# A change to a kernel

A Trainium2 kernel in raw Bass. Each change is traced through the code before it is run; then its result is given, and at the end why.

## The inputs

From the reference program:

~~~python
kernel_name = 'mk_vit_tower_cls_d4_tok_img1024_r4_e944b1'
~~~

The reference program's inputs, by name, type and shape:

~~~text
x: float32 [8, 256, 256, 1]
cls_tok: float32 [1, 1, 256]
L0_tok_Wa: float32 [1024, 1]
L0_tok_ba: float32 [1]
L0_tok_Wd1: float32 [3072, 3]
L0_tok_bd1: float32 [3]
L0_tok_Wd2: float32 [12288, 3]
L0_tok_bd2: float32 [3]
L0_tok_Wd3: float32 [49152, 3]
L0_tok_bd3: float32 [3]
L0_attn_Wk: float32 [64, 256]
L0_attn_Wv: float32 [64, 256]
L0_attn_Wq: float32 [64, 256]
L0_attn_Wg: float32 [1, 256]
L0_attn_bg: float32 [1]
L0_attn_Wo: float32 [256, 64]
L0_ffn_norm_scale: float32 [256]
L0_ffn_w_router: float32 [8, 256]
L0_ffn_w_up: float32 [8, 1024, 256]
L0_ffn_w_down: float32 [8, 256, 512]
L1_attn_Wq_down: float32 [256, 1024]
L1_attn_Wk_down: float32 [256, 1024]
L1_attn_Wv_down: float32 [256, 1024]
L1_attn_Wq_up_c: float32 [64, 8]
L1_attn_Wq_up_e: float32 [64, 8]
L1_attn_Wk_up_c: float32 [64, 8]
L1_attn_Wk_up_e: float32 [64, 8]
L1_attn_Wv_up: float32 [64, 16]
L1_attn_Wc: float32 [256, 256]
L1_ffn_w_router: float32 [16, 256]
L1_ffn_gate_up_proj: float32 [16, 256, 1024]
L1_ffn_down_proj: float32 [16, 512, 256]
L1_ffn_w_gate: float32 [512, 256]
L1_ffn_w_up: float32 [512, 256]
L1_ffn_w_down: float32 [256, 512]
L2_attn_Win_f: float32 [1024, 256]
L2_attn_convw_f: float32 [512, 4]
L2_attn_convb_f: float32 [512]
L2_attn_Wx_f: float32 [80, 512]
L2_attn_Wdt_f: float32 [512, 16]
L2_attn_bdt_f: float32 [512]
L2_attn_Alog_f: float32 [512, 32]
L2_attn_Dp_f: float32 [512]
L2_attn_Wout_f: float32 [256, 512]
L2_attn_ln_g_f: float32 [256]
L2_attn_ln_b_f: float32 [256]
L2_attn_Win_b: float32 [1024, 256]
L2_attn_convw_b: float32 [512, 4]
L2_attn_convb_b: float32 [512]
L2_attn_Wx_b: float32 [80, 512]
L2_attn_Wdt_b: float32 [512, 16]
L2_attn_bdt_b: float32 [512]
L2_attn_Alog_b: float32 [512, 32]
L2_attn_Dp_b: float32 [512]
L2_attn_Wout_b: float32 [256, 512]
L2_attn_ln_g_b: float32 [256]
L2_attn_ln_b_b: float32 [256]
L2_attn_Wfuse: float32 [256, 512]
L2_attn_bfuse: float32 [256]
L2_ffn_gate_w: float32 [8, 256]
L2_ffn_down_w: float32 [8, 64, 256]
L2_ffn_down_b: float32 [8, 64]
L2_ffn_up_w: float32 [8, 256, 64]
L2_ffn_up_b: float32 [8, 256]
L3_attn_W_Q: float32 [256, 256]
L3_attn_W_K: float32 [256, 256]
L3_attn_W_V: float32 [256, 256]
L3_attn_W_K_prime: float32 [256, 256]
L3_attn_W_O: float32 [256, 256]
L3_attn_alpha: float32 []
L3_ffn_router_w: float32 [32, 256]
L3_ffn_router_b: float32 [32]
L3_ffn_weights1: float32 [32, 256, 64]
L3_ffn_bias1: float32 [32, 64]
L3_ffn_weights2: float32 [32, 64, 256]
L3_ffn_bias2: float32 [32, 256]
~~~

## The kernel

This version passes the check below. Parts that the changes do not touch are left out, as marked.

~~~python
from contextlib import ExitStack
import numpy as np
import concourse.bass as bass
from concourse import mybir
F32 = mybir.dt.float32
BF16 = mybir.dt.bfloat16
U32 = mybir.dt.uint32
ALU = mybir.AluOpType
ACT = mybir.ActivationFunctionType
AX = mybir.AxisListType.X
P = 128
B = 8
D = 256
C = D // P
IMG = 256
T = IMG + 1
TP = 3 * P
BANK = 512
# ... lines 19 to 24 left out
def signal(nc, ctx, name):
    return ctx.enter_context(nc.semaphore(name))
# ... lines 27 to 43 left out
    k.sems = ExitStack()
    k.dve_link, k.act_link, k.pool_link, k.ln_free, k.ln_mean, k.ln_var, k.ln_sqd, k.ln_cent, k.ln_std, k.ln_log, k.ffn_out = k.shared = [
        signal(nc, k.sems, name + "_" + n) for n in SHARED]
def close_section(k, sems):
    if k.old is not None:
        k.old.close()
    k.old, k.stale = k.sems, [*sems, *k.shared]
# ... lines 51 to 75 left out
def section_tokens(nc, k, img, wa, wd, tok_b):
    rows = [IMG >> l for l in range(4)]
    cols = [8 >> l for l in range(4)]
    BB = 2
    G = 32
    open_section(nc, k, "tokens")
    with ExitStack() as ctx:
        sb = lambda name, shape: ctx.enter_context(nc.sbuf_tensor("tok_" + name, shape, F32))
# ... lines 84 to 216 left out
def layer_norm(nc, k, block, first=0):
    sq, rstd, ps = [k.ln_sq, k.ln_cen], k.ln_rstd, k.ln_ps
    def tensor(pe, use=None):
        def mean(i):
# ... lines 221 to 278 left out
def section_memory(nc, k, wqv, wk, wg, bg, wo):
    M = 64
# ... lines 281 to 284 left out
    with ExitStack() as ctx:
        sb = lambda name, shape: ctx.enter_context(nc.sbuf_tensor("mem_" + name, shape, F32))
        ps = lambda name, shape: ctx.enter_context(nc.psum_tensor("mem_" + name, shape, F32))
# ... lines 288 to 469 left out
U = B * G
RING, NB, NE = 3, 6, 4
# ... lines 472 to 510 left out
def section_attention(nc, k, tag, causal, scale, con, w_q, w_k, w_v, w_o, fold=None, rope=None, w_k2=None, alpha=None, normed=0):
    A = 2 if w_k2 is not None else 1
    QS = 2 if rope else 1
# ... lines 514 to 516 left out
    with ExitStack() as ctx:
        sb = lambda name, shape, dt=F32: ctx.enter_context(nc.sbuf_tensor(tag + "_" + name, shape, dt))
        ps = lambda name, shape: ctx.enter_context(nc.psum_tensor(tag + "_" + name, shape, F32))
        wq, wk = sb("wq", [P, QS, C, G * P]), sb("wk", [P, A, C, G * P])
# ... lines 521 to 529 left out
        pl = sb("pl", [HEADS, 2, A, 256])
# ... lines 531 to 546 left out
        free = [signal(nc, k.sems, tag + "_free%d" % n) for n in range(RING)]
# ... lines 548 to 563 left out
        with nc.Block() as block:
# ... lines 565 to 624 left out
            def _(pe):
# ... lines 626 to 672 left out
                def scores(u, a, jp):
                    row, col = 0 <= u + 1 < U, 0 <= u < U
# ... lines 675 to 727 left out
                def values(u, a):
                    i, g = u // G, u % G
                    ua = u * A + a
                    if ua >= 2:
                        pe.wait_ge(s["os_in"], ua - 1)
                    dst = po[:, ua % 2]
                    if A == 2:
                        read_out(pe, "lk", u)
                        pe.wait_ge(s["vl_in"], i + 1)
                        nc.tensor.matmul(dst[:, 0:256], vlb[:, i % 2, g].rearrange("p j w -> p (j w)"), pl[:, u % 2, a, :], start=True, stop=False)
                    read_out(pe, "v", i)
                    read_out(pe, "s2", u, a, 1)
                    read_out(pe, "s2", u, a, 0)
                    for t in range(2):
                        for jp in (1, 0):
                            e = (ua * 2 + 1 - jp) % NE
                            for o in range(2):
                                j = 2 * jp + o
                                q0 = t * P if causal else 0
                                ins = nc.tensor.matmul(dst[32 * j:32 * j + 32, q0:256], va[:, i % 2, t, g * J4 + j, :], ex[:, e, o, t * 256:t * 256 + 256 - q0],
                                                       start=(A == 1 and t == 0), stop=(t == 1))
                    ins.then_inc(s["av_done"], 1)
# ... lines 750 to 819 left out
            def _(act):
# ... lines 821 to 851 left out
                def invert(u):
                    done(act, "d", u)
                    if u >= 2:
                        act.wait_ge(s["og_in"], u - 1)
                    r = rc[:, u % 2].rearrange("p a t -> p (a t)")
                    nc.scalar.activation(r, bank("d", u)[:, 0, 0:A * 256], ACT.Ln).then_inc(s["log_in"], 1)
                    act.wait_ge(s["log_in"], u + 1)
                    released(nc.scalar.activation(r, r, ACT.Exp, scale=-1.0), "d", u)
# ... lines 860 to 1035 left out
def section_mamba(nc, k, con, dirs, bfuse, normed=0):
# ... lines 1037 to 1039 left out
    with ExitStack() as ctx:
        sb = lambda name, shape, dt=F32: ctx.enter_context(nc.sbuf_tensor("ssm_" + name, shape, dt))
        ps = lambda name, shape: ctx.enter_context(nc.psum_tensor("ssm_" + name, shape, F32))
# ... lines 1043 to 1065 left out
        py = ps("py", [P, 2, BANK])
# ... lines 1067 to 1073 left out
        SUB = 4 * NCH
# ... lines 1075 to 1091 left out
            def link(ins):
                n[0] += 1
                assert n[0] <= per
                ins.then_inc(sem, 1)
                eng.wait_ge(sem, u * per + n[0])
            return link
        with nc.Block() as block:
# ... lines 1099 to 1152 left out
                    def link(ins, w):
                        n[0] += w
                        ins.then_inc(s["soft_link"], w)
                        pool.wait_ge(s["soft_link"], u * 3 * DJ + n[0])
# ... lines 1157 to 1383 left out
            def _(act):
# ... lines 1385 to 1464 left out
                def body(u, v, d, before, after):
                    for n in range(NCH):
# ... lines 1467 to 1476 left out
                        for m in range(4):
                            free = Turn(u, SUB, 4)(4 * (n - 1) + m + 1) if n or before is not None else None
# ... lines 1479 to 1540 left out
            def _(dve):
# ... lines 1542 to 1551 left out
                nc.vector.tensor_tensor(w_out[:], w_out[:], w_mid[:].unsqueeze(3).broadcast_to([P, 2, DJ, D]), ALU.subtract).then_inc(s["w_ready"], 1)
# ... lines 1553 to 1563 left out
                def out_last(u):
                    dve.wait_ge(s["sum_l"], u + 1)
                    nc.vector.tensor_reduce(y_l[:, 0, :], t_l[:], AX, ALU.add).then_inc(s["y_last"], 1)
                def scale(u):
                    dve.wait_ge(s["std"], u + 1)
                    nc.vector.tensor_tensor(k.ln_cen[:], k.ln_cen[:], pm[:, 1, 0:T].unsqueeze(1).broadcast_to([P, C, T]), ALU.mult).then_inc(s["scaled"], 1)
# ... lines 1570 to 1578 left out
                def product(u, v, p):
# ... lines 1580 to 1584 left out
                    nc.vector.tensor_tensor(b2, b2, dtu2[:, v, j:j + 1, 0:L].broadcast_to([P, 2, L]), ALU.mult).then_inc(s["b_set"], 1)
# ... lines 1586 to 1620 left out
def section_adapters(nc, k, w_g, w_d, b_d, w_u, b_u):
    E, BN = 8, 64
    HC = E * BN // P
    open_section(nc, k, "adapters")
    with ExitStack() as ctx:
        sb = lambda name, shape, dt=F32: ctx.enter_context(nc.sbuf_tensor("ada_" + name, shape, dt))
        ps = lambda name, shape: ctx.enter_context(nc.psum_tensor("ada_" + name, shape, F32))
        wg, wd, wu = sb("wg", [P, C, E]), sb("wd", [P, C, E * BN]), sb("wu", [P, HC, D])
        bd, bu = sb("bd", [P, HC]), sb("bu", [P, C, E])
        iota = sb("iota", [P, E])
# ... lines 1631 to 1639 left out
        pl = ps("pl", [P, BANK])
        ph = ps("ph", [P, 2, 2, BANK])
        py = k.ln_ps
        s = {n: signal(nc, k.sems, "ada_" + n) for n in "w_in pooled logits sm_in sm_out diag_set spread gates_set h_done h_act h_scaled y_done y_out".split()}
        ln_tensor, ln_scalar, ln_vector = layer_norm(nc, k, None)
        with nc.Block() as block:
# ... lines 1646 to 1651 left out
            def _(pe):
# ... lines 1653 to 1677 left out
                nc.tensor.matmul(pl[:, 0:B * E], k.ones[0:B, 0:P], diag[:].rearrange("p b e -> p (b e)"), start=True, stop=True).then_inc(s["spread"], 1)
# ... lines 1679 to 1699 left out
            def _(dve):
# ... lines 1701 to 1705 left out
                def scale(i):
# ... lines 1707 to 1719 left out
                nc.vector.tensor_scalar(lg[:], pl[0:B, 0:E], st[:, 0:1], None, ALU.subtract).then_inc(s["sm_in"], 1)
# ... lines 1721 to 1736 left out
                nc.vector.tensor_tensor(diag[:], wt[:].unsqueeze(1).broadcast_to([B, B, E]), k.ident[0:B, 0:B].unsqueeze(2).broadcast_to([B, B, E]), ALU.mult).then_inc(s["diag_set"], 1)
# ... lines 1738 to 1753 left out
NTOK = B * T
NCK = -(-NTOK // P)
def chunk_width(m):
    return min(P, NTOK - m * P)
NTOK = B * T
NCK = -(-NTOK // P)
def chunk_width(m):
    return min(P, NTOK - m * P)
def section_sparse(nc, k, tag, E, top, w_router, w_up, w_down, b_router=None, scale=None, shared=False, ahead=0):
    K = 2 if top == "softmax2" else 1
    rms = top == "softmax2"
    glu = top != "one"
# ... lines 1766 to 1772 stand in the diff
    with ExitStack() as ctx:
# ... lines 1774 to 1784 stand in the diff
        hotb = sb("hotb", [P, E, NCK], BF16)
        mx, st, gt = sb("mx", [P, 2, NCK]), sb("st", [P, NCK]), sb("gt", [P, 3, NCK])
# ... lines 1787 to 1793 stand in the diff
        tok = sb("tok", [P, NCK, 2 * E + D])
        rstd = sb("rstd", [P, 2, 1 + rms, T])
        if rms:
            xn, eps2 = sb("xn", [P, 2, C, T]), sb("eps2", [P, 1])
        xr, xt = sb("xr", [P, XR, D]), sb("xt", [P, 2, C, P])
        if glu:
            up, down = sb("up", [P, WR, C, 2 * HID]), sb("down", [P, WR, J, D])
            act_g, hid, ht = sb("actg", [P, HID]), sb("hid", [P, 2, HID]), sb("ht", [P, J, P])
# ... lines 1802 to 1823 stand in the diff
        chunks_of = [[m for m in range(NCK) if (m * P + chunk_width(m) - 1) // T == i] for i in range(B)]
        n_r = 3 + (1 if rms else 0) + (1 if top == "one" else 0)
        flat = lambda ap: ap.rearrange("p c b t -> p c (b t)")
        xf, hf = flat(k.x[:]), flat(k.h[:])
        per_chunk = lambda ap: ap.unsqueeze(2).broadcast_to([P, NCK, E])
        per_expert = lambda ap: ap.unsqueeze(1).broadcast_to([P, NCK, E])
        turned_view = lambda ap: ap.rearrange("p e m -> p m e")
# ... lines 1831 to 1836 stand in the diff
            return pu[:, 0, v, 0:EH * NCK] if EH < E else pz[:, 1, 0:E * NCK]
        with nc.Block() as block:
            @block.sync
            def _(sp):
                sp.dma_start(w_r[:], w_router).then_inc(s["r_in"], 16)
                sp.dma_start(iota[:], k.iota.partition_broadcast(P)).then_inc(s["r_in"], 16)
                sp.dma_start(tri_f[:], k.tri).then_inc(s["r_in"], 16)
                if rms:
                    sp.dma_start(sc[:], scale).then_inc(s["r_in"], 16)
                if top == "one":
                    sp.dma_start(rb[:], b_router.partition_broadcast(P)).then_inc(s["r_in"], 16)
# ... lines 1848 to 1855 stand in the diff
                    if b >= WR:
                        sp.wait_ge(s["y_ps"], b - WR + 1)
                    if shared and b == WR - 1:
                        sp.wait_ge(s["sh_out"], B)
                    e = sp.value_load(eb[0:1, b:b + 1], min_val=0, max_val=E - 1)
                    if glu:
                        sp.dma_start(up[:, v], w_up[bass.ds(e, 1)].rearrange("o p c f -> p (o c) f")).then_inc(wsem[v], 16)
# ... lines 1863 to 1903 stand in the diff
                    if i >= 2:
                        pe.wait_ge(s["cent"], i - 1)
                    for c in range(C):
                        ins = nc.tensor.matmul(pu[:, i % 2, 0, 0:T], k.mean[:], k.h[:, c, i % B, :], start=(c == 0), stop=(c == C - 1))
                    ins.then_inc(s["mean"], 1)
                def variance(i):
                    pe.wait_ge(s["sqd"], i + 1)
                    if i >= 2:
                        pe.wait_ge(s["log"], i - 1)
                    for c in range(C):
                        ins = nc.tensor.matmul(pu[:, i % 2, 1, 0:T], k.mean[:], sq[i % 2][:, c, :], start=(c == 0), stop=(c == C - 1))
                    ins.then_inc(s["var"], 1)
                def turn_and_route(i):
                    if i == 0:
                        pe.wait_ge(s["rw_set"], 1)
                    for m in chunks_of[i]:
                        w = chunk_width(m)
                        at = slice(m * P, m * P + w)
                        pe.wait_ge(s["free"], i + 1)
                        if m >= 2:
                            pe.wait_ge(s["tok_out"], m - 1)
                        for c in range(C):
                            ins = nc.tensor.matmul(pl[0:w, m % 2, c * (E + P):(c + 1) * (E + P)], xf[:, c, at], rw[:, c, :], start=True, stop=True)
                        ins.then_inc(s["turned"], 1)
# ... lines 1928 to 1959 left out
                if shared:
                    pe.wait_ge(s["s_in"], 32)
                    pe.wait_ge(s["tok_out"], NCK)
                    for i in range(2):
                        shared_image(i)
                pe.wait_ge(s["hot_in"], 1)
                for v, (lo, hi) in enumerate(halves):
                    h2 = hotb[:, lo:hi, :].rearrange("p e m -> p (e m)")
# ... lines 1968 to 1977 stand in the diff
                    pe.wait_ge(xsem[b % XR], 16 * (b // XR + 1))
                    if b >= XB:
                        pe.wait_ge(s["xt_in"], b - XB + 1)
                    for c in range(C):
                        ins = nc.tensor.transpose(px(b)[:, c * P:c * P + P], xr[:, b % XR, c * P:c * P + P], k.ident[:])
                    ins.then_inc(s["xt_ps"], 1)
                def widen(b, g):
                    if g or not glu:
                        pe.wait_ge(s["xt_in"], b + 1)
                        pe.wait_ge(wsem[b % WR], (32 if glu else 16) * (b // WR + 1))
                        if b >= 2:
                            pe.wait_ge(s["hid_in"], b - 1)
# ... lines 1990 to 1994 left out
                    ins.then_inc(s["up_done"], 1)
                def turn_hidden(b):
                    pe.wait_ge(s["hid_in"], b + 1)
                    if b:
                        pe.wait_ge(s["ht_in"], b)
                    for j in range(J):
                        ins = nc.tensor.transpose(pz[:, 0, j * P:j * P + P], hid[:, b % 2, j * P:j * P + P], k.ident[:])
                    ins.then_inc(s["ht_ps"], 1)
                def narrow(b):
                    pe.wait_ge(s["ht_in"] if glu else s["hid_in"], b + 1)
                    if b:
                        pe.wait_ge(s["y_in"], b)
# ... lines 2007 to 2011 left out
                    ins.then_inc(s["y_ps"], 1)
                for b in range(XB):
                    turn_rows(b)
                for b in range(NBLK + 1):
                    if b < NBLK:
                        widen(b, 1)
                    if glu:
                        if b:
                            turn_hidden(b - 1)
                        if b < NBLK:
                            widen(b, 0)
                    if b + XB < NBLK:
                        turn_rows(b + XB)
                    if b:
                        narrow(b - 1)
# ... lines 2027 to 2043 stand in the diff
                    if m - 3 in ends:
                        variance(B + ends[m - 3])
            @block.scalar
            def _(act):
                act.preload_act_table_set("natural_log_exp_and_others")
                def square(i):
                    act.wait_ge(s["cent"], i + 1)
                    if i >= 2:
                        act.wait_ge(s["var"], i - 1)
                    nc.scalar.activation(sq[i % 2][:], k.x[:, :, i % B, :], ACT.Square).then_inc(s["sqd"], 1)
                def root(i):
                    act.wait_ge(s["var"], i + 1)
                    if i >= 2:
                        act.wait_ge(s["free"], i - 1)
                    if rms and i < B:
                        nc.scalar.activation(rstd[:, i % 2, 1], pu[:, i % 2, 1, 0:T], ACT.Ln, bias=eps2[:, 0:1], scale=1.0 + 1e-6)
                    nc.scalar.activation(rstd[:, i % 2, 0], pu[:, i % 2, 1, 0:T], ACT.Ln, bias=k.eps[:, 0:1]).then_inc(s["log"], 1)
                    act.wait_ge(s["log"], i + 1)
                    r = rstd[:, i % 2] if i < B else rstd[:, i % 2, 0]
                    nc.scalar.activation(r, r, ACT.Exp, scale=-0.5).then_inc(s["std"], 1)
                def take_tokens(i):
                    for m in chunks_of[i]:
                        w = chunk_width(m)
                        act.wait_ge(s["turned"], m + 1)
                        nc.scalar.copy(tok[0:w, m, :], pl[0:w, m % 2, 0:2 * E + D]).then_inc(s["tok_out"], 1)
# ... lines 2069 to 2077 left out
                if glu:
                    act.wait_ge(s["gate_in"], 1)
                    nc.scalar.activation(gt[:, 2, :], gt[:, 2, :], ACT.Exp).then_inc(s["exp_in"], 1)
                if top == "sigmoid1":
                    act.wait_ge(s["gate_set"], 1)
                    act.wait_ge(s["tok_out"], NCK)
                    for m in range(NCK):
                        w = chunk_width(m)
                        nc.scalar.activation(tok[0:w, m, rows], tok[0:w, m, rows], ACT.Copy, scale=gt[0:w, 0, m:m + 1]).then_inc(s["tok_set"], 1)
# ... lines 2087 to 2092 stand in the diff
                        if n >= 2:
                            act.wait_ge(s["sh_hid"], n - 1)
                        nc.scalar.activation(sg[:, n % 2, :], pu[:, n % 2, 1, 0:T], ACT.Silu).then_inc(s["sh_act"], 1)
                def take_rows(b):
                    act.wait_ge(s["xt_ps"], b + 1)
                    if b >= 2:
                        act.wait_ge(s["up_done"], 2 * (b - 1))
                    nc.scalar.copy(xt[:, b % 2].rearrange("p c t -> p (c t)"), px(b)[:, 0:D]).then_inc(s["xt_in"], 1)
                def activate(b):
                    if glu:
                        act.wait_ge(s["up_done"], 2 * b + 1)
                        if b:
                            act.wait_ge(s["hid_in"], b)
                        nc.scalar.activation(act_g[:], pu[:, b % 2, 1, :], ACT.Silu).then_inc(s["g_act"], 1)
                    else:
                        act.wait_ge(s["up_done"], b + 1)
                        if b >= 2:
                            act.wait_ge(s["y_ps"], b - 1)
                        nc.scalar.activation(ht[0:64, b % 2, :], pu[0:64, b % 2, 0, 0:P], ACT.Relu, bias=wt[0:64, b % WR, 128 + D:129 + D]).then_inc(s["hid_in"], 1)
                def take_result(b):
                    act.wait_ge(s["y_ps"], b + 1)
# ... lines 2114 to 2121 stand in the diff
                    if b < NBLK:
                        activate(b)
                    if glu and b + 1 < NBLK:
                        take_rows(b + 1)
                    if b:
                        take_result(b - 1)
                if ahead:
                    act.preload_act_table_set("natural_log_exp_and_others")
                for i in range(ahead + 1):
                    if i < ahead:
                        square(B + i)
                    if i:
                        root(B + i - 1)
# ... lines 2135 to 2141 stand in the diff
                link(nc.vector.memset(lg[:, NCK - 1, :], 0.0))
                nc.vector.memset(keep[:, :, 0:1], 0.0)
                nc.vector.memset(valid[:, NCK - 1:NCK], 0.0)
                if not glu:
# ... lines 2146 to 2148 left out
                def center(i):
                    dve.wait_ge(s["mean"], i + 1)
                    nc.vector.tensor_tensor(k.x[:, :, i % B, :], k.h[:, :, i % B, :], pu[:, i % 2, 0, 0:T].unsqueeze(1).broadcast_to([P, C, T]), ALU.subtract).then_inc(s["cent"], 1)
                def normalize(i):
                    dve.wait_ge(s["std"], i + 1)
                    xb = k.x[:, :, i % B, :]
                    by = lambda g: rstd[:, i % 2, g].unsqueeze(1).broadcast_to([P, C, T])
                    if rms and i < B:
                        if i >= 2:
                            dve.wait_ge(s["skipped"], i - 1)
                        nc.vector.tensor_tensor(xn[:, i % 2], xb, by(0), ALU.mult).then_inc(s["xn_set"], 1)
                        dve.wait_ge(s["xn_set"], i + 1)
# ... lines 2161 to 2164 left out
                    ins.then_inc(s["free"], 1)
                center(0)
                center(1)
                dve.wait_ge(s["r_in"], 16 * n_r)
                nc.vector.tensor_copy(tri[:], tri_f[:])
# ... lines 2170 to 2175 stand in the diff
                ins.then_inc(s["rw_set"], 1)
                for i in range(B):
                    if 0 < i < B - 1:
                        center(i + 1)
                    normalize(i)
                dve.wait_ge(s["tok_out"], NCK)
                wl = chunk_width(NCK - 1)
                for part in ((slice(0, P), slice(0, NCK - 1)), (slice(0, wl), slice(NCK - 1, NCK))):
# ... lines 2184 to 2195 left out
                if K == 2:
                    nc.vector.tensor_tensor(gt[:, 2, :], mx[:, 1, :], mx[:, 0, :], ALU.subtract).then_inc(s["gate_in"], 1)
                    link(nc.vector.tensor_tensor(wk[:], hot[:, 0], hot[:, 1], ALU.add))
                    nc.vector.tensor_tensor(turned_view(hotb[:]), wk[:], per_chunk(valid[:]), ALU.mult).then_inc(s["hot_in"], 1)
                else:
                    if glu:
                        nc.vector.tensor_scalar(gt[:, 2, :], mx[:, 0, :], -1.0, None, ALU.mult).then_inc(s["gate_in"], 1)
                    nc.vector.tensor_tensor(turned_view(hotb[:]), hot[:, 0], per_chunk(valid[:]), ALU.mult).then_inc(s["hot_in"], 1)
                if glu:
                    dve.wait_ge(s["exp_in"], 1)
                    link(nc.vector.tensor_scalar(gt[:, 0, :], gt[:, 2, :], 1.0, None, ALU.add))
# ... lines 2207 to 2215 stand in the diff
                def shared_add(i):
                    dve.wait_ge(s["sh_out"], i + 1)
                    nc.vector.tensor_tensor(k.h[:, :, i, :], k.h[:, :, i, :], pl[:, :, 0:T], ALU.add).then_inc(s["sh_add"], 1)
# ... lines 2219 to 2225 left out
                dve.wait_ge(s["ranked"], 1)
# ... lines 2227 to 2233 left out
                link(nc.vector.tensor_reduce(eb_f[:], ebc[:], AX, ALU.add))
                link(nc.vector.tensor_scalar(eb[:], eb_f[:], float(E - 1), None, ALU.min))
                link(nc.vector.tensor_tensor(nb[:], binc[:], nb[:], ALU.subtract))
                for v, (lo, hi) in enumerate(halves):
                    grid = lambda ap: ap.rearrange("p (e m) -> p e m", m=NCK)
                    link(nc.vector.tensor_tensor(pos[:, lo:hi, :], inc[:, lo:hi, :], grid(total_ps(v)), ALU.subtract))
                    link(nc.vector.tensor_tensor(pos[:, lo:hi, :], pos[:, lo:hi, :], grid(rank_ps(v)), ALU.add))
# ... lines 2241 to 2251 stand in the diff
                    if b >= 2:
                        dve.wait_ge(s["ht_ps"], b - 1)
                    nc.vector.tensor_tensor(hid[:, b % 2, :], pu[:, b % 2, 0, :], act_g[:], ALU.mult).then_inc(s["hid_in"], 1)
                def take_hidden(b):
                    dve.wait_ge(s["ht_ps"], b + 1)
                    if b:
                        dve.wait_ge(s["y_ps"], b)
                    nc.vector.tensor_copy(ht[:].rearrange("p j t -> p (j t)"), pz[:, 0, :]).then_inc(s["ht_in"], 1)
                def take_rows(b):
                    dve.wait_ge(s["xt_ps"], b + 1)
                    if b >= 2:
                        dve.wait_ge(s["up_done"], b - 1)
                    nc.vector.tensor_copy(xt[:, b % 2].rearrange("p c t -> p (c t)"), px(b)[:, 0:D]).then_inc(s["xt_in"], 1)
# ... lines 2265 to 2267 left out
                if glu:
                    for b in range(NBLK + 1):
                        if b:
                            take_hidden(b - 1)
                        if b < NBLK:
                            multiply(b)
                if rms:
# ... lines 2275 to 2290 stand in the diff
                    if m - 1 in ends:
                        center(B + ends[m - 1])
                    if m - 4 in ends:
                        normalize(B + ends[m - 4])
# ... lines 2295 to 2301 stand in the diff
        k = Kit()
        k.const_set, k.loads, k.stored, k.passed = [signal(nc, ctx, name) for name in ("const_set", "loads", "stored", "passed")]
        k.old, k.stale = None, []
# ... lines 2305 to 2309 left out
        k.mean = sb("mean", [P, P])
        k.ident = sb("ident", [P, P])
# ... lines 2312 to 2315 left out
        k.iota, k.tri, k.ctx = a["iota"], a["tri"], ctx
# ... lines 2317 to 2347 left out
def kmajor(w):
    K, M = w.shape
    return np.ascontiguousarray(w.reshape(K // P, P, M).transpose(1, 0, 2))
def kmajors(w):
    E, K, M = w.shape
    return np.ascontiguousarray(w.reshape(E, K // P, P, M).transpose(0, 2, 1, 3))
def pad_rows(w):
    M = w.shape[1]
    q = w.reshape(G, J4, DH, M)
    return np.concatenate([q, np.zeros_like(q)], axis=2).reshape(G, P, M).transpose(1, 0, 2)
def pad_cols(w):
    K = w.shape[0]
    q = w.reshape(K, HEADS, DH)
    return kmajor(np.concatenate([q, np.zeros_like(q)], axis=2).reshape(K, HEADS * 32))
def rope_tables():
# ... lines 2363 to 2370 left out
    return np.tile(tab, (1, 4, 1)).transpose(1, 0, 2)
# ... lines 2372 to 2381 left out
    return c.transpose(1, 0, 2), np.stack([mask, mask.T], axis=1), ind
def layouts(i):
# ... lines 2384 to 2390 left out
    a["tok_b"] = np.concatenate([i["L0_tok_bd1"], i["L0_tok_bd2"], i["L0_tok_bd3"], i["L0_tok_ba"]])
    a["mem_wqv"] = kmajor(np.concatenate([i["L0_attn_Wq"].T, i["L0_attn_Wv"].T], axis=1))
    a["mem_wk"] = kmajor(i["L0_attn_Wk"].T)
# ... lines 2394 to 2400 stand in the diff
    a["moe0_up"] = kmajors(i["L0_ffn_w_up"].transpose(0, 2, 1))
    a["moe0_down"] = kmajors(i["L0_ffn_w_down"].transpose(0, 2, 1))
    a["moe1_r"] = kmajor(i["L1_ffn_w_router"].T)
    gu = i["L1_ffn_gate_up_proj"]
    shared_up = np.concatenate([i["L1_ffn_w_up"].T, i["L1_ffn_w_gate"].T], axis=1)
    a["moe1_up"] = kmajors(np.concatenate([np.concatenate([gu[:, :, 512:], gu[:, :, :512]], axis=2), shared_up[None]]))
    a["moe1_down"] = kmajors(np.concatenate([i["L1_ffn_down_proj"], i["L1_ffn_w_down"].T[None]]))
# ... lines 2408 to 2410 left out
    turned = np.arange(8) ^ 1
# ... lines 2412 to 2461 left out
~~~

## The check

Each version is built for the chip and then run in the instruction-level simulator with its race detector on. The run must end, and the outputs must be finite and agree with the reference within bounds. A version can fail by a data race, a semaphore race, a deadlock, NaN or inf, wrong values, a read of memory that it has not written, or a refusal by the build. The simulator fills memory that was never written with NaN and refuses most reads of bytes that still belong to an earlier tile. The race detector takes semaphore waits and drains, with what follows from them, as order. Queue order serves between TensorE's matmuls and transposes, except in the row-tile case below; on another engine it does not order a compute instruction's write after an earlier compute instruction's read, whatever the distance. It also counts as data races, when nothing orders them, two engines on one PSUM bank and 32-partition quadrant, reads included; two matmuls from different row tiles of one tiling mode into one bank and quadrant; and two Pool instructions in which different Q7 cores both read or both write the same 16 partitions, the cores being counted from each operand's start partition. A wait on an engine's compute instruction covers its earlier compute instructions. Most reads of SBUF or PSUM bytes last written under another tensor's name are refused, padding included.

## Change 1, to the kernel above

~~~diff
--- before.py
+++ after.py
@@ -1766,7 +1766,9 @@
     NBLK = (K * NTOK + E * (P - 1)) // P
     HID = 512
     J = HID // P
-    WR, XR, YR, GR = (3, 4, 3, 4) if glu else (6, 6, 4, 4)
+    WR, XR, YR, GR = (3, 4, 3, 6) if glu else (6, 6, 4, 6)
+    NR = K * NCK
+    ROWS = NCK * P
     XB = 1 if glu else 2
     EH = E // 2 if E > 16 else E
     open_section(nc, k, tag)
@@ -1774,11 +1776,17 @@
         sb = lambda name, shape, dt=F32: ctx.enter_context(nc.sbuf_tensor(tag + "_" + name, shape, dt))
         ps = lambda name, shape: ctx.enter_context(nc.psum_tensor(tag + "_" + name, shape, F32))
         w_r, rb, sc = sb("wr", [P, C, E]), sb("rb", [P, E]), sb("sc", [P, C])
-        iota = sb("iota", [P, 48])
+        iota = sb("iota", [P, P])
         iorev, k128 = sb("iorev", [P, E]), sb("k128", [P, NCK])
         tri_f, tri = sb("trif", [P, P]), sb("tri", [P, P], BF16)
         oneb = sb("oneb", [P, P], BF16)
-        zero, valid = sb("zero", [P, D]), sb("valid", [P, NCK])
+        valid = sb("valid", [P, NCK])
+        pid, spare = sb("pid", [P, 1]), sb("spare", [P, NBLK])
+        blk, place = sb("blk", [P, K, NCK]), sb("place", [P, K, NCK])
+        at_row, at_blk = sb("atrow", [P, NR, P], BF16), sb("atblk", [P, NR, 3, NBLK], BF16)
+        inv, row = sb("inv", [P, 3, NBLK]), sb("row", [P, 2, NBLK])
+        row_x, row_y = sb("rowx", [P, NBLK], U32), sb("rowy", [P, NBLK], U32)
+        gdiag = sb("gdiag", [P, K, NCK, P]) if K == 2 else None
         keep = sb("keep", [P, EH, NCK])
         lg, wk = sb("lg", [P, NCK, E]), sb("wk", [P, NCK, E])
         hot = sb("hot", [P, K, NCK, E])
@@ -1787,7 +1795,7 @@
         inc, pos = sb("inc", [P, E, NCK]), sb("pos", [P, E, NCK])
         cmp_ = sb("cmp", [P, E, NCK])
         nb, binc = sb("nb", [P, E]), sb("binc", [P, E])
-        slot_f, slot = sb("slotf", [P, 2, NCK]), sb("slot", [P, 2, NCK], U32)
+        slot_f = sb("slotf", [P, K, NCK])
         ebc = sb("ebc", [1, NBLK, E])
         eb_f, eb = sb("ebf", [1, NBLK]), sb("eb", [1, NBLK], mybir.dt.int32)
         rw = sb("rw", [P, C, E + P])
@@ -1802,22 +1810,22 @@
         else:
             wt, ht = sb("wt", [P, WR, 2 * 64 + D + 1]), sb("ht", [64 + 1, 2, P])
         yo = sb("yo", [P, YR, D])
-        yg, ym = sb("yg", [P, GR, K, D]), sb("ym", [P, 2, D])
+        yg = sb("yg", [P, GR, K, D])
         sg, sh = (sb("sg", [P, 2, T]), sb("sh", [P, 2, T])) if shared else (None, None)
         pu = ps("pu", [P, 2, 2, BANK])
         pz = ps("pz", [P, 2, BANK])
         pl = k.ln_ps
-        x_dram = nc.dram_tensor(tag + "_x_dram", [NBLK * P, D], F32).ap()
-        y_dram = nc.dram_tensor(tag + "_y_dram", [NBLK * P, D], F32).ap()
-        names = ("r_in s_in zero_set zeroed rw_set mean cent sqd var log std free xn_set skipped turned tok_out hot_in ranked gate_in exp_in gate_set "
-                 "tok_set routed xt_ps xt_in up_done g_act hid_in ht_ps ht_in y_ps y_in mixed ym_ps combined "
+        x_dram = nc.dram_tensor(tag + "_x_dram", [ROWS, D], F32).ap()
+        y_dram = nc.dram_tensor(tag + "_y_dram", [K * ROWS + NBLK * P, D], F32).ap()
+        y_back = y_dram[0:K * ROWS].rearrange("(j r) d -> r j d", j=K)
+        names = ("r_in s_in x_out pid_set onehot inverted row_x_set row_y_set gdiag_set rw_set mean cent sqd var log std free xn_set skipped turned tok_out hot_in ranked gate_in exp_in gate_set "
+                 "tok_set routed xt_ps xt_in up_done g_act hid_in ht_ps ht_in y_ps y_in mixed combined "
                  "sh_up sh_act sh_hid sh_out sh_add").split()
         s = {n: signal(nc, k.sems, tag + "_" + n) for n in names}
         wsem = [signal(nc, k.sems, tag + "_w_in%d" % v) for v in range(WR)]
-        xsem = [signal(nc, k.sems, tag + "_x_in%d" % v) for v in range(XR)]
-        ysem = [signal(nc, k.sems, tag + "_y_out%d" % v) for v in range(YR)]
-        scattered = signal(nc, k.ctx, tag + "_scattered")
-        gsem = [signal(nc, k.ctx, tag + "_g_in%d" % v) for v in range(GR)]
+        xsem = [signal(nc, k.ctx, tag + "_x_in%d" % v) for v in range(XR)]
+        ysem = [signal(nc, k.ctx, tag + "_y_out%d" % v) for v in range(YR)]
+        gsem = [signal(nc, k.sems, tag + "_g_in%d" % v) for v in range(GR)]
         sq = [k.ln_sq, k.ln_cen]
         rows = slice(E, E + D)
         ends = {((i + 1) * T - 1) // P: i for i in range(ahead)}
@@ -1831,6 +1839,8 @@
         halves = [(0, EH)] + ([(EH, E)] if EH < E else [])
         def px(b):
             return pl[:, 0] if glu else pz[:, b % 2]
+        def slots_ps():
+            return pz[:, 0, 0:3 * NBLK].rearrange("p (q b) -> p q b", q=3)
         def rank_ps(v):
             return pz[:, v, 0:EH * NCK]
         def total_ps(v):
@@ -1848,8 +1858,6 @@
                 if shared:
                     sp.dma_start(up[:, WR - 1], w_up[E]).then_inc(s["s_in"], 16)
                     sp.dma_start(down[:, WR - 1], w_down[E]).then_inc(s["s_in"], 16)
-                sp.wait_ge(s["zero_set"], 1)
-                sp.dma_start(x_dram.rearrange("(r p) d -> p r d", p=P), zero[:].unsqueeze(1).broadcast_to([P, NBLK, D])).then_inc(s["zeroed"], 16)
                 clear_stale(sp, k)
                 def load_weights(b):
                     v = b % WR
@@ -1863,41 +1871,43 @@
                         sp.dma_start(down[:, v], w_down[bass.ds(e, 1)].rearrange("o p c f -> p (o c) f")).then_inc(wsem[v], 16)
                     else:
                         sp.dma_start(wt[:, v], w_up[bass.ds(e, 1)].rearrange("o p f -> p (o f)")).then_inc(wsem[v], 16)
-                def load_rows(b):
-                    if b >= XR:
-                        sp.wait_ge(s["xt_ps"], b - XR + 1)
-                    sp.dma_start(xr[:, b % XR], x_dram[b * P:b * P + P]).then_inc(xsem[b % XR], 16)
+                for m in range(NCK):
+                    w = chunk_width(m)
+                    sp.wait_ge(s["tok_set"], m + 1)
+                    sp.dma_start(x_dram[m * P:m * P + w], tok[0:w, m, rows]).then_inc(s["x_out"], 16)
                 sp.wait_ge(s["routed"], 1)
-                ahead = WR - 1
-                for b in range(ahead):
+                for b in range(NBLK):
                     load_weights(b)
-                sp.wait_ge(scattered, 16 * K * NCK)
-                for b in range(ahead):
-                    load_rows(b)
-                for b in range(ahead, NBLK):
-                    load_rows(b)
-                    load_weights(b)
+                for v in range(YR):
+                    sp.wait_ge(ysem[v], 16 * len(range(v, NBLK, YR)))
+                for m in range(NCK):
+                    w = chunk_width(m)
+                    if m >= GR:
+                        sp.wait_ge(s["mixed"], m - GR + 1)
+                    sp.dma_start(yg[0:w, m % GR], y_back[m * P:m * P + w]).then_inc(gsem[m % GR], 16)
             @block.gpsimd
             def _(pool):
                 if rms:
                     for i in range(B):
                         pool.wait_ge(s["xn_set"], i + 1)
                         nc.gpsimd.tensor_tensor(k.h[:, :, i, :], k.h[:, :, i, :], xn[:, i % 2], ALU.add).then_inc(s["skipped"], 1)
-                pool.wait_ge(s["zeroed"], 16)
-                pool.wait_ge(s["routed"], 1)
-                for m in range(NCK):
-                    w = chunk_width(m)
-                    pool.wait_ge(s["tok_set"], m + 1)
-                    for j in range(K):
-                        nc.gpsimd.indirect_dma_start(x_dram, bass.IndirectOffsetOnAxis(ap=slot[0:w, j, m:m + 1], axis=0), tok[0:w, m, rows], None).then_inc(scattered, 16)
-                for v in range(YR):
-                    pool.wait_ge(ysem[v], 16 * len(range(v, NBLK, YR)))
-                for m in range(NCK):
-                    w = chunk_width(m)
-                    if m >= GR:
-                        pool.wait_ge(s["mixed"], m - GR + 1)
-                    for j in range(K):
-                        nc.gpsimd.indirect_dma_start(yg[0:w, m % GR, j, :], None, y_dram, bass.IndirectOffsetOnAxis(ap=slot[0:w, j, m:m + 1], axis=0)).then_inc(gsem[m % GR], 16)
+                pool.wait_ge(s["x_out"], 16 * NCK)
+                pool.wait_ge(s["row_x_set"], 1)
+                def fetch(b):
+                    if b >= XR:
+                        pool.wait_ge(s["xt_ps"], b - XR + 1)
+                    nc.gpsimd.indirect_dma_start(xr[:, b % XR], None, x_dram, bass.IndirectOffsetOnAxis(ap=row_x[:, b:b + 1], axis=0)).then_inc(xsem[b % XR], 16)
+                def send(b):
+                    if b == 0:
+                        pool.wait_ge(s["row_y_set"], 1)
+                    pool.wait_ge(s["y_in"], b + 1)
+                    nc.gpsimd.indirect_dma_start(y_dram, bass.IndirectOffsetOnAxis(ap=row_y[:, b:b + 1], axis=0), yo[:, b % YR, :], None).then_inc(ysem[b % YR], 16)
+                behind = XR + XB + 1
+                for b in range(NBLK + behind):
+                    if b < NBLK:
+                        fetch(b)
+                    if b >= behind:
+                        send(b - behind)
             @block.tensor
             def _(pe):
                 def mean(i):
@@ -1968,10 +1978,20 @@
                     nc.tensor.matmul(rank_ps(v), tri[:], h2, start=True, stop=True)
                     ins = nc.tensor.matmul(total_ps(v), oneb[:], h2, start=True, stop=True)
                 ins.then_inc(s["ranked"], 1)
+                def invert():
+                    pe.wait_ge(s["onehot"], 1)
+                    for n in range(NR):
+                        ins = nc.tensor.matmul(slots_ps(), at_row[:, n, :], at_blk[:, n], start=(n == 0), stop=(n == NR - 1))
+                    ins.then_inc(s["inverted"], 1)
                 if shared:
                     for i in range(2, B):
                         shared_image(i)
+                        if i == 3:
+                            invert()
                     pe.wait_ge(s["sh_add"], B)
+                else:
+                    invert()
+                pe.wait_ge(s["row_x_set"], 1)
                 pe.wait_ge(s["tok_out"], NCK)
                 pe.wait_ge(s["routed"], 1)
                 def turn_rows(b):
@@ -2027,17 +2047,19 @@
                 pe.wait_ge(s["y_in"], NBLK)
                 for m in range(NCK):
                     w = chunk_width(m)
-                    if K == 2:
-                        pe.wait_ge(s["mixed"], m + 1)
-                        src = ym[0:w, m % 2, :]
-                    else:
-                        pe.wait_ge(gsem[m % GR], 16 * (m // GR + 1))
-                        src = yg[0:w, m % GR, 0, :]
+                    pe.wait_ge(gsem[m % GR], 16 * (m // GR + 1))
+                    if m == 0 and K == 2:
+                        pe.wait_ge(s["gdiag_set"], 1)
                     if m >= 2:
                         pe.wait_ge(s["combined"], m - 1)
                     for c in range(C):
-                        ins = nc.tensor.transpose(pl[:, m % 2, c * P:c * P + w], src[:, c * P:c * P + P], k.ident[0:w, 0:w])
-                    ins.then_inc(s["ym_ps"] if K == 2 else s["mixed"], 1)
+                        dst, y = pl[:, m % 2, c * P:c * P + w], yg[0:w, m % GR, :, c * P:c * P + P]
+                        if K == 2:
+                            for j in range(K):
+                                ins = nc.tensor.matmul(dst, y[:, j, :], gdiag[0:w, j, m, 0:w], start=(j == 0), stop=(j == K - 1))
+                        else:
+                            ins = nc.tensor.transpose(dst, y[:, 0, :], k.ident[0:w, 0:w])
+                    ins.then_inc(s["mixed"], 1)
                     if m - 1 in ends:
                         pe.wait_ge(s["combined"], m)
                         mean(B + ends[m - 1])
@@ -2087,6 +2109,12 @@
                 else:
                     act.wait_ge(s["tok_out"], NCK)
                     act.sem_inc(s["tok_set"], NCK)
+                if K == 2:
+                    act.wait_ge(s["gate_set"], 1)
+                    for j in range(K):
+                        for m in range(NCK):
+                            ins = nc.scalar.activation(gdiag[:, j, m, :], k.ident[:], ACT.Copy, scale=gt[:, j, m:m + 1])
+                    ins.then_inc(s["gdiag_set"], 1)
                 if shared:
                     for n in range(B * J):
                         act.wait_ge(s["sh_up"], n + 1)
@@ -2114,8 +2142,6 @@
                     if b >= YR:
                         act.wait_ge(ysem[b % YR], 16 * (b // YR))
                     nc.scalar.activation(yo[:, b % YR, :], pl[:, 1, 0:D], ACT.Copy if glu else ACT.Relu).then_inc(s["y_in"], 1)
-                    act.wait_ge(s["y_in"], b + 1)
-                    act.dma_start(y_dram[b * P:b * P + P], yo[:, b % YR, :]).then_inc(ysem[b % YR], 16)
                 if glu:
                     take_rows(0)
                 for b in range(NBLK + 1):
@@ -2135,7 +2161,6 @@
             @block.vector
             def _(dve):
                 link = Link(dve, k.dve_link)
-                nc.vector.memset(zero[:], 0.0).then_inc(s["zero_set"], 1)
                 nc.vector.memset(keep[:], 1.0)
                 nc.vector.memset(oneb[:], 1.0)
                 nc.vector.memset(valid[:], 1.0)
@@ -2170,6 +2195,10 @@
                 nc.vector.tensor_scalar(iorev[:], iota[:, 0:E], -1.0, float(E), ALU.mult, ALU.add)
                 link(nc.vector.tensor_scalar(k128[:], iota[:, 0:NCK], float(P), None, ALU.mult))
                 link(nc.vector.memset(valid[0:chunk_width(NCK - 1), NCK - 1:NCK], 1.0))
+                link(nc.vector.tensor_reduce(pid[:], tri_f[:], AX, ALU.add))
+                link(nc.vector.tensor_scalar(pid[:], pid[:], -1.0, float(P - 1), ALU.mult, ALU.add))
+                link(nc.vector.tensor_scalar(spare[:], iota[:, 0:NBLK], float(P), float(K * ROWS), ALU.mult, ALU.add))
+                link(nc.vector.tensor_scalar(spare[:], spare[:], pid[:, 0:1], None, ALU.add))
                 for c, (at, eye) in enumerate(((0, E), (P, 0))):
                     nc.vector.tensor_copy(rw[:, c, at:at + E], w_r[:, c, :])
                     ins = nc.vector.tensor_copy(rw[:, c, eye:eye + P], k.ident[:])
@@ -2207,9 +2236,8 @@
                     ins = nc.vector.reciprocal(gt[:, 0, :], gt[:, 0, :])
                     if K == 2:
                         link(ins)
-                        link(nc.vector.tensor_tensor(gt[:, 1, :], gt[:, 2, :], gt[:, 0, :], ALU.mult))
-                    else:
-                        ins.then_inc(s["gate_set"], 1)
+                        ins = nc.vector.tensor_tensor(gt[:, 1, :], gt[:, 2, :], gt[:, 0, :], ALU.mult)
+                    ins.then_inc(s["gate_set"], 1)
                 def shared_hidden(n):
                     dve.wait_ge(s["sh_act"], n + 1)
                     nc.vector.tensor_tensor(sh[:, n % 2, :], pu[:, n % 2, 0, 0:T], sg[:, n % 2, :], ALU.mult).then_inc(s["sh_hid"], 1)
@@ -2241,11 +2269,40 @@
                 link(nc.vector.scalar_tensor_tensor(out=pos[:], in0=nb[:].unsqueeze(2).broadcast_to([P, E, NCK]), scalar=float(P), in1=pos[:], op0=ALU.mult, op1=ALU.add))
                 for j in range(K):
                     link(nc.vector.tensor_tensor(wk[:], hot[:, j], turned_view(pos[:]), ALU.mult))
-                    link(nc.vector.tensor_reduce(slot_f[:, j, :], wk[:], AX, ALU.add))
-                nc.vector.tensor_copy(slot[:, 0:K, :], slot_f[:, 0:K, :]).then_inc(s["routed"], 1)
+                    ins = nc.vector.tensor_reduce(slot_f[:, j, :], wk[:], AX, ALU.add)
+                    ins.then_inc(s["routed"], 1) if j == K - 1 else link(ins)
+                dve.wait_ge(s["routed"], 1)
+                link(nc.vector.tensor_scalar(blk[:], slot_f[:], 1.0 / P, -(P - 1) / (2.0 * P), ALU.mult, ALU.add))
+                link(nc.vector.tensor_scalar(blk[:], blk[:], 8388608.0, None, ALU.add))
+                link(nc.vector.tensor_scalar(blk[:], blk[:], -8388608.0, None, ALU.add))
+                link(nc.vector.scalar_tensor_tensor(out=place[:], in0=blk[:], scalar=-float(P), in1=slot_f[:], op0=ALU.mult, op1=ALU.add))
+                link(nc.vector.tensor_scalar(blk[:], blk[:], 1.0, None, ALU.add))
+                link(nc.vector.tensor_tensor(blk[:], blk[:], valid[:].unsqueeze(1).broadcast_to([P, K, NCK]), ALU.mult))
+                over = lambda ap, n: ap.rearrange("p j m -> p (j m)").unsqueeze(2).broadcast_to([P, NR, n])
+                each = lambda ap, n: ap.unsqueeze(1).broadcast_to([P, NR, n])
+                link(nc.vector.tensor_tensor(at_blk[:, :, 0, :], over(blk[:], NBLK), each(iota[:, 1:NBLK + 1], NBLK), ALU.is_equal))
+                nc.vector.tensor_scalar(at_blk[:, :, 1, :], at_blk[:, :, 0, :], pid[:, 0:1], None, ALU.mult)
+                nc.vector.tensor_tensor(at_blk[:, :, 2, :], at_blk[:, :, 0, :], iota[:, 0:NR].unsqueeze(2).broadcast_to([P, NR, NBLK]), ALU.mult)
+                nc.vector.tensor_tensor(at_row[:], over(place[:], P), each(iota[:], P), ALU.is_equal).then_inc(s["onehot"], 1)
+                def take_rows_of_slots():
+                    dve.wait_ge(s["inverted"], 1)
+                    link(nc.vector.tensor_copy(inv[:], slots_ps()))
+                    link(nc.vector.scalar_tensor_tensor(out=row[:, 0, :], in0=inv[:, 2, :], scalar=float(P), in1=inv[:, 1, :], op0=ALU.mult, op1=ALU.add))
+                    if K == 2:
+                        link(nc.vector.tensor_scalar(row[:, 1, :], row[:, 0, :], float(ROWS), -float(ROWS), ALU.is_ge, ALU.mult))
+                        link(nc.vector.tensor_tensor(row[:, 1, :], row[:, 1, :], row[:, 0, :], ALU.add))
+                    nc.vector.tensor_copy(row_x[:], row[:, K - 1, :]).then_inc(s["row_x_set"], 1)
+                    link(nc.vector.tensor_tensor(inv[:, 0, :], inv[:, 0, :], spare[:], ALU.mult))
+                    link(nc.vector.tensor_tensor(inv[:, 0, :], spare[:], inv[:, 0, :], ALU.subtract))
+                    link(nc.vector.tensor_tensor(row[:, 0, :], row[:, 0, :], inv[:, 0, :], ALU.add))
+                    nc.vector.tensor_copy(row_y[:], row[:, 0, :]).then_inc(s["row_y_set"], 1)
                 if shared:
                     for i in range(2, B):
                         shared_image(i)
+                        if i == 3:
+                            take_rows_of_slots()
+                else:
+                    take_rows_of_slots()
                 def multiply(b):
                     dve.wait_ge(s["g_act"], b + 1)
                     dve.wait_ge(s["up_done"], 2 * b + 2)
@@ -2275,16 +2332,7 @@
                     dve.wait_ge(s["skipped"], B)
                 for m in range(NCK):
                     w = chunk_width(m)
-                    if K == 2:
-                        dve.wait_ge(gsem[m % GR], 32 * (m // GR + 1))
-                        if m >= 2:
-                            dve.wait_ge(s["ym_ps"], m - 1)
-                        y = yg[0:w, m % GR]
-                        link(nc.vector.tensor_scalar(ym[0:w, m % 2, :], y[:, 0, :], gt[0:w, 0, m:m + 1], None, ALU.mult))
-                        nc.vector.scalar_tensor_tensor(out=ym[0:w, m % 2, :], in0=y[:, 1, :], scalar=gt[0:w, 1, m:m + 1], in1=ym[0:w, m % 2, :], op0=ALU.mult, op1=ALU.add).then_inc(s["mixed"], 1)
-                        dve.wait_ge(s["ym_ps"], m + 1)
-                    else:
-                        dve.wait_ge(s["mixed"], m + 1)
+                    dve.wait_ge(s["mixed"], m + 1)
                     src = pl[:, m % 2, 0:C * P].rearrange("p (c t) -> p c t", c=C)[:, :, 0:w]
                     dst = hf[:, :, m * P:m * P + w]
                     nc.vector.tensor_tensor(dst, dst, src, ALU.add).then_inc(s["combined"], 1)
@@ -2295,7 +2343,7 @@
                 dve.wait_ge(s["combined"], NCK)
                 if ahead:
                     dve.wait_ge(s["free"], B + ahead)
-        close_section(k, [*s.values(), *wsem, *xsem, *ysem])
+        close_section(k, [*s.values(), *wsem, *gsem])
 def build(nc, a, out, last):
     with ExitStack() as ctx:
         sb = lambda name, shape, dt=F32: ctx.enter_context(nc.sbuf_tensor(name, shape, dt))
@@ -2394,7 +2442,7 @@
     a["mem_wg"] = i["L0_attn_Wg"].reshape(C, P).T
     a["mem_bg"] = i["L0_attn_bg"]
     a["mem_wo"] = i["L0_attn_Wo"].T
-    a["iota"] = np.arange(48, dtype=np.float32)
+    a["iota"] = np.arange(P, dtype=np.float32)
     a["tri"] = np.triu(np.ones((P, P), np.float32), 1)
     a["moe0_r"] = kmajor(i["L0_ffn_w_router"].T)
     a["moe0_scale"] = i["L0_ffn_norm_scale"].reshape(C, P).T
~~~

### Trace

1. Hunks in order.
- `GR` goes 4→6; new `NR = K*NCK`, `ROWS = NCK*P` = 2176.
- `iota` widens to [P,P]; `zero`, `slot`, `ym` go; new `pid, spare, blk, place, at_row, at_blk, inv, row, row_x, row_y, gdiag`.
- `x_dram` becomes [2176,D], `y_dram` [K*ROWS+NBLK*P,D], with view `y_back`; new semaphores; `xsem`/`ysem` move to `k.ctx`, `gsem` to `k.sems`.
- `slots_ps()` = `pz[:,0,0:3*NBLK]`.
- SP: zero fill and row loads go; it stores `tok` to `x_dram` (`x_out`) and loads `yg` from `y_back`.
- Pool: gathers `xr` by `row_x`, scatters `yo` by `row_y`.
- PE: `invert()` into `pz` bank 0; the final mix becomes matmuls with `gdiag`.
- ACT: builds `gdiag`; its `y_dram` store goes.
- DVE: `pid`, `spare`, `gate_set` for K=2, the one-hots, `take_rows_of_slots`; the old mix goes.
- The `close_section` list; host `iota` of 128.

2. Pool loop order. `behind = XR + XB + 1`. For glu, XR=4 and XB=1 give behind=6. For non-glu, 6+2+1=9. Trip b issues `fetch(b)`, then `send(b-behind)`. `send(j)` therefore comes after `fetch(j+behind)`, and `fetch(b)` blocks on `xt_ps >= b-XR+1`. Glu: `send(0)` follows `fetch(6)`, which needs `xt_ps>=3`, that is `turn_rows(2)`. In general `send(j)` needs `turn_rows(j+2)`.

3. Does PE reach `turn_rows(j+2)` without `send(j)`? PE trip b issues `widen(b,1)`, `turn_hidden(b-1)`, `widen(b,0)`, `turn_rows(b+XB)`, `narrow(b-1)`. So `turn_rows(j+2)` lies in trip j+1 and follows `narrow(j-1)` of trip j. `narrow(j-1)` waits on `y_in >= j-1`, which is `take_result(j-2)`. That waits on `ysem[b % YR] >= 16*(b//YR)`, i.e. `send(j-2-YR)` = `send(j-5)`. `turn_rows(j+2)` also waits `xt_in >= j+2`, i.e. ACT `take_rows(j+1)` in ACT trip j, after `take_result(j-2)`: again `send(j-5)`. `widen(j+1,0)` and `turn_hidden(j)` need `hid_in >= j+1`, so `activate(j)`, also after `take_result(j-2)`. All of these sends are earlier in Pool's order, so this direction has no cycle.

4. The other direction: `send(j)` blocks on `y_in >= j+1` and precedes `fetch(j+7)`. `y_in >= j+1` needs `narrow(j)` in trip j+1, after `turn_rows(j+2)`, which needs `fetch(j+2)`, already issued. `take_result(j)` needs `send(j-3)`, also earlier. For j=0: fetch 0..6, then `send(0)`; fetch 4, 5, 6 need `turn_rows` 0, 1, 2, reachable with no send. Non-glu: `send(j)` follows `fetch(j+9)`, which needs `turn_rows(j+3)` in trip j+1, the same relation with YR=4. At the tail only sends remain. No deadlock arises here.

5. `yo` slot reuse. `take_result(3)` waits `ysem[0]>=16`, which is `send(0)` complete. `send(3)` cannot issue before `y_in>=4`, so each semaphore has one DMA in flight. For `xsem`, `fetch(4)` waits `xt_ps>=1`, after PE passed `xsem[0]>=16`. For `gsem`, load m≥6 waits `mixed>=m-5`; there is one DMA per chunk now and PE waits `16*(m//GR+1)`, which matches. `x_out` is waited on only at the full `16*NCK` = 272.

6. `pz` bank 0. It holds `rank_ps(0)`, read by DVE in the `pos` lines before `routed`. `onehot` is incremented by a later DVE instruction, and `invert` waits on it, so the write follows those reads. DVE reads `slots_ps()` after `inverted`. Later PE writes to `pz[:,0]` (`turn_hidden`, `px`) come after `pe.wait_ge(s["row_x_set"], 1)`. Size: for K=2, NBLK = (4112+127E)//128, about 40 for E=8, so 3·NBLK fits 512 columns. Whether `shared_image(4..7)` touches `pz` on PE lies in left-out lines. The printed shared lines use `pu` and `pl` only.

7. Shared interleave. PE: images 2, 3, `invert` (needs `onehot`), then image 4. DVE issues `onehot` before its image 2, then images 2, 3, then waits `inverted`. PE image 3 needs DVE `sh_hid`/`sh_add` of images ≤3, all ahead of that wait. No cycle follows.

8. Index arithmetic. With slot = 128q+r, `slot/128 - 127/256` = q + (2r-127)/256, whose offset stays within ±0.496. For q≥1, adding 2^23 rounds to q. For slot 0, 2^23 − 0.496 lies below 2^23, where the fp32 spacing is 0.5. It rounds to 8388607.5, not 8388608, so `blk` = −0.5 after the subtraction.

9. Following that case. For q=0 the offset is negative for r≤63. An offset below −0.25 rounds to −0.5: (2r−127)/256 < −0.25 gives r<31.5, so slots 0..31. At r=32 the offset is −63/256 = −0.246, which rounds to 0. For slots 0..31, `place` = slot+64, and `blk+1` = 0.5, which equals no entry of `iota[:, 1:NBLK+1]`. Their `at_blk` rows are all zero, so `inv[:, :, 0]` is 0 on partitions 0..31. The three ops are separate instructions writing the fp32 tile `blk`, so the rounding takes place.

10. Are slots 0..31 used? `nb` becomes `binc - nb`, an exclusive prefix of block counts, so the first expert with tokens starts at block 0, and the `tri` rank counts from 0. Slot 0 is always taken; slots to 31 are taken when that expert has 32 rows. For those slots `row_x` = 0, so token 0 is gathered. `row_y` = `spare`, so the result goes past `K*ROWS`. The true rows j·2176+128m+p of `y_dram` receive no write.

11. Consequence. SP's load `yg[0:w, m % GR] <- y_back[m*P:m*P+w]` reads both j planes for every valid token, the unwritten rows among them. Nothing in the diff fills `y_dram`. The simulator fills such memory with NaN. The NaN row enters the matmul with `gdiag` and spreads over the chunk's columns since 0·NaN is NaN, or it passes through the transpose for K=1. It is added into `hf` and reaches the output.

12. Remaining places. `pid` = 127 − (127−p) = p. `at_blk` values p≤127 and n≤33 are exact in bf16. `gdiag` is built after `gate_set` and read after `gdiag_set`. `gate_set` for K=2 no longer links on DVE, and the DVE readers of `gt[:,1]` are gone. The two mix groups per bank run one after the other on disjoint columns, and each completes before the next start. Spare rows K·ROWS+128b+p are unique and in bounds. `x_dram` rows 2056..2175 are never gathered. SP's `tok_set` waits precede `routed` and depend on ACT only. Space grows by about 8.7+8.2+17.4+6 KB for K=2; the total cannot be formed from the printed lines.

13. Weighing. The order checks close on printed waits. The rounding fault of steps 8–11 is certain on every schedule. It leaves up to 32 rows of `y_dram` unwritten in the first sparse section, and these are then loaded. A refusal for space would come earlier but is not shown. The load could be reported as a read of unwritten memory, but never-written memory is filled with NaN, so the forecast is NaN carried through `yg` into `k.h` and the outputs.

Verdict before the run: it produces NaN or inf (chance of passing: 5 in 100).

### Result

The version produced NaN or inf.

~~~text
NonfiniteError: moe0_y_dram has 7936 nan elements, 12.109375%
~~~

## Trying a fix

Steps 8 to 11 found this. 7936 elements are 31 rows of 256 in `moe0_y_dram`; 12.109375% makes the read 65536, one two-plane 128-row chunk load. Step 9 loses 32 slots, so one row likely lies in another chunk. The rounding constant must keep unit spacing below zero too.

~~~diff
--- before.py
+++ after.py
@@ -2274,6 +2274,6 @@
                 dve.wait_ge(s["routed"], 1)
                 link(nc.vector.tensor_scalar(blk[:], slot_f[:], 1.0 / P, -(P - 1) / (2.0 * P), ALU.mult, ALU.add))
-                link(nc.vector.tensor_scalar(blk[:], blk[:], 8388608.0, None, ALU.add))
-                link(nc.vector.tensor_scalar(blk[:], blk[:], -8388608.0, None, ALU.add))
+                link(nc.vector.tensor_scalar(blk[:], blk[:], 12582912.0, None, ALU.add))
+                link(nc.vector.tensor_scalar(blk[:], blk[:], -12582912.0, None, ALU.add))
                 link(nc.vector.scalar_tensor_tensor(out=place[:], in0=blk[:], scalar=-float(P), in1=slot_f[:], op0=ALU.mult, op1=ALU.add))
                 link(nc.vector.tensor_scalar(blk[:], blk[:], 1.0, None, ALU.add))
~~~

At 12582912 the fp32 spacing is 1 on both sides, so offsets within 127/256 of q round to q for block 0 as well. Every valid row then gets its slot and its write. The patch adds no instruction, wait or byte. What remains is a fault in the final mix or the later sparse sections that the NaN hid; the printed waits and sizes show none. Chance of passing: 82 in 100.

The patched version passed the check.

The pass confirms that the new constant cures the fault: both changed lines are needed together, so neither awaits a separate test. It adds no wait and gives up no overlap or part of the change. That the 32nd row lies in another chunk remains a guess, resting on the routing and on left-out lines, as its "likely" admits; the patched version was not run on a chip.

## Why change 1 failed

The rule is fp32 arithmetic in the code: adding a large constant rounds to whole numbers only while every sum stays where the spacing is 1, and just below 2^23 it is 0.5. With 12582912.0 = 1.5×2^23 the sums stay between 2^23 and 2^24.

Before the change nothing was rounded: `slot_f` was copied straight to `slot`, and ACT stored each whole block of `y_dram`.

A chip would be harmed: the Trainium skill, "VectorE: DVE Perf Modes", gives the engine's compute as fp32, so the same tokens would get leftover DRAM contents (not run).

The trace in hindsight. Steps 8 and 9 decided it; slots 0..31 recount correctly.

Step 8's "For q≥1, adding 2^23 rounds to q" holds: at q=1 the smallest sum is 2^23+0.504. Step 12 is wrong that the `tok_set` waits "depend on ACT only": ACT alone increments `tok_set`, but it first waits on `tok_out`, which follows PE's `turned`, and for `sigmoid1` on DVE's `gate_set`. Step 12's space sum counts only what is added: the removed `zero`, `slot` and `ym` give back about 3 KB per partition. Neither slip bore on the failure.

The first result settles that the build had space and that the unwritten rows surface as NaN; the check stopped at `moe0_y_dram`, ahead of the spread into `hf` that step 11 followed. "Up to 32 rows" fits the report.

Step 6 rested on left-out `shared_image` lines and an assumed E=8; step 10 rested on left-out lines for `binc`. The patched version keeps the ordering of steps 2–7 unchanged, and it passed.

To carry over. When a change computes a floor or round by adding and subtracting a large fp32 constant, run the smallest and the largest input by hand: every sum must stay where the spacing is 1, and a negative value added to 2^23 falls below 2^23, where the spacing is 0.5 at most. If the result feeds an `is_equal` one-hot that builds scatter rows, check which rows then get no write.
